# A change to a kernel

A Trainium2 kernel in raw Bass. Each change is traced through the code before it is run; then its result is given, and at the end why.

## The inputs

From the reference program:

~~~python
kernel_name = 'mk_vit_tower_cls_d2_tok_img512_r4_6244b1'
~~~

The reference program's inputs, by name, type and shape:

~~~text
x: float32 [32, 3, 64, 64]
cls_tok: float32 [1, 1, 128]
L0_tok_W: float32 [128, 768]
L0_tok_b: float32 [128]
L0_attn_wq: complex64 [8, 16, 16]
L0_attn_wk: complex64 [8, 16, 16]
L0_attn_wv: complex64 [8, 16, 16]
L0_attn_w1: complex64 [128, 128]
L0_attn_w2: complex64 [128, 128]
L0_attn_gn_scale: float32 [128]
L0_attn_gn_bias: float32 [128]
L0_ffn_gate_w: float32 [8, 128]
L0_ffn_gate_b: float32 [8]
L0_ffn_sw1: float32 [2, 512, 128]
L0_ffn_sb1: float32 [2, 512]
L0_ffn_sw2: float32 [2, 128, 512]
L0_ffn_sb2: float32 [2, 128]
L0_ffn_rw1: float32 [8, 512, 128]
L0_ffn_rb1: float32 [8, 512]
L0_ffn_rw2: float32 [8, 128, 512]
L0_ffn_rb2: float32 [8, 128]
L1_attn_w_qkv: float32 [128, 1536]
L1_attn_b_qkv: float32 [1536]
L1_attn_th1: float32 [8, 8]
L1_attn_th2: float32 [8, 8]
L1_attn_w_out: float32 [512, 128]
L1_attn_b_out: float32 [128]
L1_ffn_Wg: float32 [128, 32]
L1_ffn_W1: float32 [32, 128, 128]
L1_ffn_b1: float32 [32, 128]
L1_ffn_W2: float32 [32, 128, 128]
L1_ffn_b2: float32 [32, 128]
~~~

## The kernel

This version passes the check below. Parts that the changes do not touch are left out, as marked.

~~~python
from contextlib import ExitStack
import numpy as np
import concourse.bass as bass
from concourse import mybir
F32 = mybir.dt.float32
I32 = mybir.dt.int32
U32 = mybir.dt.uint32
F32R = mybir.dt.float32r
BF16 = mybir.dt.bfloat16
ALU = mybir.AluOpType
ACT = mybir.ActivationFunctionType
AX = mybir.AxisListType
B, S, D = 32, 17, 128
T = B * S
IMGS = 7
GT = IMGS * S
G = -(-T // GT)
KC = 6
H, E16 = 8, 16
EA, FF, FC = 10, 512, 4
NS = 2
ER = EA - NS
BS = 128
NB = (2 * T + ER * (BS - 1)) // BS
QUADS = NB // 4
REGION = 1024
REGION_BITS = 10
ROOMS = 64 * BS
RW = D + 4
SPARE = 16 * BS
RING = 3
WRING = 8
NX = 8
STEPS = 4
WIDE = FF + FC + FC * D
SHARED_BANKS = (6, 7, 6, 7, 6)
DH = 64
HALF = T // 2
NEAR = 2 * GT
PARTS = (slice(0, NEAR), slice(NEAR, T))
QK_BANKS = ((0, 1, 2, 3), (4, 5, 2, 3))
HC = 4
EM = 32
CAP = int(np.ceil(1.25 * 2 * T / EM))
PAIRS = EM // 2
ROOM = 64
TAKEN = 48
WHOLE = 112
WHOLE_LAST = 64
STRIDE = 1024
SPARE_ROOM = 5 * BS
PIECES = ((0, 2), (2, 8), (8, PAIRS))
LAST = G - 1
BY_POW = 2
FILLS = 17
ROUTER_BANK = (0, 1, 0, 1, 5)
TURN_BANK = (5, 0, 4, 0)
FILL_BANK = (7, None, 0, 2)
VG_BANKS = (5, 6, 7, 5, 6)
V_BANKS = (7, 6)
EPS = 1e-5
def rows(g):
    return min(GT, T - g * GT)
def cols(g):
    return slice(g * GT, g * GT + rows(g))
def build(nc, dram, out):
    with ExitStack() as ctx:
        def sb(name, shape, dt=F32):
            return ctx.enter_context(nc.sbuf_tensor(name, shape, dt))
        def sb_in(scope, name, shape, dt=F32):
            return scope.enter_context(nc.sbuf_tensor(name, shape, dt))
        def sem(name):
            return ctx.enter_context(nc.semaphore(name))
        ps = ctx.enter_context(nc.psum_tensor("ps", [128, 8, 512], F32))
        ident = sb("ident", [128, 128])
        gate_w = sb("gate_w", [128, ER])
        gate_b = sb("gate_b", [1, ER])
        iota = sb("iota", [GT, EM])
        route_c = sb("route_c", [GT, STEPS + ER * ER + NX])
        room_base = sb("room_base", [1, ER + EM], BF16)
        zeros = sb("zeros", [128, 5 * RW])
        eps_col = sb("eps_col", [GT, 1])
        warm = sb("warm", [1, 1])
        sb2_all = sb("sb2_all", [GT, NS, D])
        pair_ids = sb("pair_ids", [GT, 2 * G], I32)
        spare_row = sb("spare_row", [128, NB], U32)
        result_row = sb("result_row", [128, NB], U32)
        xm = sb("xm", [128, G, 2, RW])
        ln_std = sb("ln_std", [GT, G])
        ones_row = sb("ones_row", [NS, 128])
        b1_cols = sb("b1_cols", [128, NS * FC])
        b2_all = sb("b2_all", [128, ER, D])
        one = sb("one", [128, 1])
        filler = sb("filler", [128, 512], BF16)
        minus_half = sb("minus_half", [GT, 1])
        ln_var = sb("ln_var", [GT, G])
        w_qkv = sb("w_qkv", [128, 3 * H * DH])
        b_qk = sb("b_qk", [128, 8])
        b_v = sb("b_v", [GT, H * DH])
        th1 = sb("th1", [GT, H * H])
        th2 = sb("th2", [HC * S, 2, H])
        sel_m = sb("sel_m", [GT, S])
        w_out = sb("w_out", [128, 4, D])
        b_out = sb("b_out", [GT, D])
        block = sb("block", [GT, GT])
        block_scaled = sb("block_scaled", [GT, GT])
        router_w = sb("router_w", [128, EM])
        before = sb("before", [GT, GT], BF16)
        ones = sb("ones", [GT, GT], BF16)
        moe_b1 = sb("moe_b1", [128, EM])
        h = sb("h", [GT, G, D])
        xn = sb("xn", [GT, G, D])
        xT = sb("xT", [128, T])
        bn = sb("bn", [GT, G, 6])
        mv = sb("mv", [GT, G, 2])
        ln_rstd = sb("ln_rstd", [GT, G])
        top8 = sb("top8", [GT, G, 8])
        top_i = sb("top_i", [GT, G, 8], U32)
        first2 = sb("first2", [GT, G, 2, ER], BF16)
        either = sb("either", [GT, G, ER], BF16)
        room_of = sb("room_of", [GT, 4, ER])
        room = sb("room", [128, G, 2], U32)
        over = sb("over", [GT, ER, STEPS])
        n_blocks = sb("n_blocks", [GT, ER])
        n_before = sb("n_before", [GT, ER, ER])
        start_at = sb("start_at", [GT, ER])
        past = sb("past", [1, NX, ER - 1])
        past_room = sb("past_room", [1, NX, ER - 1])
        room_step = sb("room_step", [1, ER - 1])
        room_sum = sb("room_sum", [1, NX])
        block_of = sb("block_of", [1, NX], I32)
        room_at = sb("room_at", [1, NX], I32)
        top_e = sb("top_e", [GT, G, 8])
        e_sum = sb("e_sum", [GT, G])
        pair_w = sb("pair_w", [GT, G, 2])
        marks2 = sb("marks2", [GT, G, 2, EM], BF16)
        place_of = sb("place_of", [GT, 2, EM])
        slot_rank = sb("slot_rank", [GT, G, 2])
        first_slot = sb("first_slot", [GT, G, 2])
        own_slot = sb("own_slot", [GT, G, 2])
        slot = sb("slot", [128, G, 2], U32)
        gap = sb("gap", [GT, G, 2])
        gap_sum = sb("gap_sum", [GT, G])
        pair_w2 = sb("pair_w2", [GT, G, 2])
        carried = sb("carried", [GT, G])
        fallback = sb("fallback", [GT, G])
        kept = sb("kept", [GT, G])
        result_row2 = sb("result_row2", [128, PAIRS], U32)
        mix_w = sb("mix_w", [GT, H, H, S])
        mix2_w = sb("mix2_w", [HC * S, 2, H, S])
# ... lines 151 to 233 left out
        embed_done = sem("embed_done")
        xn_ready = sem("xn_ready")
        var_ready = sem("var_ready")
        rstd_ready = sem("rstd_ready")
# ... lines 238 to 313 left out
        proj1_done = sem("proj1_done")
        h_joined = sem("h_joined")
        h_biased = sem("h_biased")
        rooms2_zero = sem("rooms2_zero")
        rank2_done = sem("rank2_done")
        slot_ready = sem("slot_ready")
        gap_ready = sem("gap_ready")
        gap_exp = sem("gap_exp")
        scattered2 = sem("scattered2")
        x2_loaded = [sem(f"x2_loaded{p}") for p in range(len(PIECES))]
        x2_turned = sem("x2_turned")
# ... lines 325 to 336 left out
        rooms = nc.dram_tensor("rooms", (ROOMS, RW), F32).ap()
        rooms2 = nc.dram_tensor("rooms2", (EM * STRIDE, RW), F32).ap()
        o_rows = nc.dram_tensor("o_rows", (SPARE + 2 * T, D), F32).ap()
# ... lines 340 to 343 left out
        def whole(g):
            return WHOLE if g < LAST else WHOLE_LAST
        def pair_rows():
            return o_rows[SPARE:, :].rearrange("(t k) d -> t (k d)", k=2)
        def load_main(eng, tile, loaded_sem, g):
            n = whole(g)
            eng.dma_start(tile[0:n, g, :, :].rearrange("p k d -> p (k d)"),
                          pair_rows()[g * GT:g * GT + n]).then_inc(loaded_sem, 16)
        def load_rest(eng, tile, rest_sem):
            eng.dma_start(tile[WHOLE:GT, 0:LAST, :, :].rearrange("p g k d -> p g (k d)"),
                          pair_rows()[0:LAST * GT].rearrange("(g p) c -> p g c", p=GT)[WHOLE:GT]).then_inc(rest_sem, 16)
            eng.dma_start(tile[WHOLE_LAST:rows(LAST), LAST, :, :].rearrange("p k d -> p (k d)"),
                          pair_rows()[LAST * GT + WHOLE_LAST:T]).then_inc(rest_sem, 16)
        def here(eng, *names):
            for n in names:
                eng.wait_ge(loaded[n], landed[n])
        def halves(ap):
            return ap.rearrange("p (a n) -> p a n", a=2)
        @blk.sync
        def _(sp):
            def load(name, dst, src):
                sp.dma_start(dst, src).then_inc(loaded[name], 16)
# ... lines 366 to 418 left out
            for g in range(G):
                load_main(sp, o_tok, o_loaded[g], g)
            sp.wait_ge(xn_ready, 3 * G)
            load("m1", m1[:], dram["m1"])
            load("m2", m2[:], dram["m2"])
# ... lines 424 to 427 left out
            sp.wait_ge(xb2_zero, 1)
            sp.wait_ge(scattered2, 16 * 2 * G)
            for p, (first, past_) in enumerate(PIECES):
                for half in range(2):
# ... lines 432 to 444 left out
        def _(pool):
            def load(name, dst, src):
                pool.dma_start(dst, src).then_inc(loaded[name], 16)
# ... lines 448 to 463 left out
            def rstd(nth, groups=range(G)):
                for g in groups:
                    pool.wait_ge(var_ready, nth * G + g + 1)
                    nc.gpsimd.tensor_tensor(ln_rstd[:, g:g + 1], ln_var[:, g:g + 1], minus_half[:],
                                            ALU.pow).then_inc(rstd_ready, 1)
# ... lines 469 to 473 left out
            def gates(g):
                n = rows(g)
                pool.wait_ge(silu_ready, g + 1)
                nc.gpsimd.tensor_tensor(gate_s[0:n, g, :], gate[0:n, g, :], gn_scale[0:n, :],
                                        ALU.mult).then_inc(gates_ready, 1)
                nc.gpsimd.tensor_tensor(gate_o[0:n, g, :], gate[0:n, g, :], gn_bias[0:n, :],
                                        ALU.mult).then_inc(gates_ready, 1)
# ... lines 481 to 488 left out
            def spread_rows(b):
                pool.wait_ge(block_out, b + 1)
                nc.gpsimd.indirect_dma_start(
                    o_rows[:], bass.IndirectOffsetOnAxis(ap=result_row[:, b:b + 1], axis=0),
                    o_sb[:, b, :], None).then_inc(o_scattered, 16)
# ... lines 494 to 516 left out
            here(pool, "b_out")
            pool.wait_ge(xn_ready, 3 * G)
            nc.gpsimd.tensor_tensor(h[:], h[:], b_out[:].unsqueeze(1).to_broadcast([GT, G, D]), ALU.add).then_inc(h_biased, 1)
            def scatter2(g):
                n = rows(g)
                pool.wait_ge(slot_ready, g + 1)
                pool.wait_ge(xn_ready, 3 * G + g + 1)
                for k in range(2):
                    if k == 1:
                        pool.wait_ge(xm_ready, G + g + 1)
                    nc.gpsimd.indirect_dma_start(
                        rooms2[:], bass.IndirectOffsetOnAxis(ap=slot[:, g, k:k + 1], axis=0),
                        xm[:, g, k, :], None).then_inc(scattered2, 16)
            def spread_rows2(j):
                past_ = ROOM + TAKEN
                pool.wait_ge(o2_ready, j + 1)
                nc.gpsimd.indirect_dma_start(
                    o_rows[:], bass.IndirectOffsetOnAxis(ap=result_row2[0:past_, j:j + 1], axis=0),
                    o2_sb[0:past_, j, :], None).then_inc(o2_scattered, 16)
# ... lines 536 to 542 left out
        def _(act):
            def turn_out(layer, groups=range(G)):
                for g in groups:
                    act.wait_ge(xn_turned, layer * G + g + 1)
                    nc.scalar.copy(xT[:, cols(g)], ps[:, TURN_BANK[layer] + g % 2, 0:rows(g)]).then_inc(xT_ready, 1)
# ... lines 548 to 559 left out
            def values_out0(g):
                n = rows(g)
                act.wait_ge(vg_done, g + 1)
                nc.scalar.copy(vg[0:n, g, :], ps[0:n, VG_BANKS[g], 0:2 * D + E16]).then_inc(vg_out, 1)
                nc.scalar.activation(gate[0:n, g, :], ps[0:n, VG_BANKS[g], 2 * D:3 * D],
                                     ACT.Silu).then_inc(silu_ready, 1)
            def heads_out(g):
                if g >= 2:
                    act.wait_ge(yc_done, g - 1)
                act.wait_ge(y_done, g + 1)
                nc.scalar.copy(yT_raw[:, g % 2, :, 0:rows(g)],
                               ps[:, 4, 0:2 * GT].rearrange("p (j n) -> p j n", j=2)[:, :, 0:rows(g)]
                               ).then_inc(yT_out, 1)
            def squares(g):
                n = rows(g)
                act.wait_ge(yc_done, g + 1)
                nc.scalar.activation(sq[0:n, g % 2, :, 0:E16], ps[0:n, 5, 0:D].rearrange("p (h e) -> p h e", h=H), ACT.Square,
                                     scale=E16 ** -0.5).then_inc(sq_ready, 1)
            def head_root(g):
                n = rows(g)
                act.wait_ge(gn_inv_ready, g + 1)
                own = slice(g * H, (g + 1) * H)
                nc.scalar.activation(gn_rstd[0:n, own], gn_inv[0:n, own], ACT.Sqrt).then_inc(grstd_ready, 1)
            def z_out(g):
                act.wait_ge(z_turned, g + 1)
                nc.scalar.copy(zT[:, cols(g)], ps[:, 6, 0:rows(g)]).then_inc(zT_ready, 1)
            def deviation(g, nth=1):
                act.wait_ge(aggr_ready, nth * G + g + 1)
                nc.scalar.activation(ln_std[:, g:g + 1], mv[:, g, 1:2], ACT.Sqrt, bias=eps_col[:, 0:1]).then_inc(std_ready, 1)
            def second_copy(g, nth=1):
                act.wait_ge(xn_ready, nth * G + g + 1)
                act.wait_ge(ids_ready, 1)
                nc.scalar.copy(xm[0:rows(g), g, 1, 0:D], xm[0:rows(g), g, 0, 0:D]).then_inc(xm_ready, 1)
            def tokens_out(g):
                turn_out(1, range(g, g + 1))
# ... lines 595 to 655 left out
            def tokens2_out(g):
                turn_out(2, range(g, g + 1))
# ... lines 658 to 674 left out
            def probs_out(g):
                bank = 5 if g < LAST else 2
                act.wait_ge(p_turned, g + 1)
                nc.scalar.copy(pT[:, g % 2, :, 0:rows(g)],
                               ps[0:HC * S, bank, 0:256].rearrange("p (c n) -> p c n", c=2)[:, :, 0:rows(g)]
                               ).then_inc(pT_ready, 1)
            def exponents(g):
                n = rows(g)
                act.wait_ge(mix_read, g + 1)
                nc.scalar.activation(sm_e[0:n, g % 2], sm_e[0:n, g % 2], ACT.Exp).then_inc(sme_ready, 1)
            def attn_out(g, p):
                n = rows(g)
                act.wait_ge(attn_turned, 2 * g + p + 1)
                nc.scalar.copy(attnT[0:n, g % 2, p, :, 0:n],
                               ps[0:n, 4 + 3 * p, 0:4 * GT].rearrange("p (c n) -> p c n", c=4)[:, :, 0:n]
                               ).then_inc(attnT_ready, 1)
            def attended_out(g):
                act.wait_ge(pv_done, g + 1)
                nc.scalar.copy(aoT[:, g % 2, :, 0:rows(g)],
                               ps[:, 3, 0:4 * GT].rearrange("p (c n) -> p c n", c=4)[:, :, 0:rows(g)]
                               ).then_inc(ao_ready, 1)
            def deviation3(g):
                act.wait_ge(aggr_ready, 3 * G + g + 1)
                nc.scalar.activation(ln_std[:, g:g + 1], mv[:, g, 1:2], ACT.Sqrt, bias=eps_col[:, 0:1]).then_inc(std_ready, 1)
            def router_out(g):
                act.wait_ge(xn_turned, 3 * G + g + 1)
                nc.scalar.copy(xT[:, cols(g)], ps[:, ROUTER_BANK[g], 0:rows(g)]).then_inc(xT_ready, 1)
# ... lines 702 to 739 left out
            second_copy(4, 3)
            act.wait_ge(gap_ready, 1)
            nc.scalar.activation(gap[:], gap[:], ACT.Exp).then_inc(gap_exp, 1)
            here(act, "moe_b1")
            def rectified(j):
                act.wait_ge(up2_done, j + 1)
                for half in range(2):
                    e = 2 * j + half
                    at = 2 * ROOM * half + ROOM * half
                    nc.scalar.activation(hid2[:, e, :], ps[:, 2 + j % 2, at:at + ROOM],
                                         ACT.Relu, bias=moe_b1[:, e:e + 1]).then_inc(hid2_ready, 1)
# ... lines 751 to 762 left out
        def _(dve):
            steps = [0]
            def step(ins):
                steps[0] += 1
                ins.then_inc(dve_step, 1)
                dve.wait_ge(dve_step, steps[0])
            def stats(nth, g):
                dve.wait_ge(h_joined, nth * G + g + 1)
                nc.vector.bn_stats(bn[:, g, :], h[:, g, :]).then_inc(stats_ready, 1)
            def aggregate(nth, g):
                dve.wait_ge(stats_ready, nth * G + g + 1)
                nc.vector.bn_aggr(mv[:, g, :], bn[:, g, :]).then_inc(aggr_ready, 1)
            def variance(nth, g):
                dve.wait_ge(aggr_ready, nth * G + g + 1)
                nc.vector.tensor_scalar(ln_var[:, g:g + 1], mv[:, g, 1:2], EPS, None,
                                        ALU.add).then_inc(var_ready, 1)
            def normalise(nth, g):
                dve.wait_ge(rstd_ready, max(nth - 1, 0) * G + g + 1)
                nc.vector.tensor_scalar(xn[:, g, :], h[:, g, :], mv[:, g, 0:1], ln_rstd[:, g:g + 1],
                                        ALU.subtract, ALU.mult).then_inc(xn_ready, 1)
            def layernorm(nth, join):
                for t in range(G + 4):
                    if t < G:
                        join(t).then_inc(h_joined, 1)
                    for late, piece in ((1, stats), (2, aggregate), (3, variance), (4, normalise)):
                        if 0 <= t - late < G:
                            piece(nth, t - late)
            nc.vector.memset(filler[:], 1.0).then_inc(filler_ready, 1)
            dve.wait_ge(zeroed, 1)
            def embedded(g):
                dve.wait_ge(embed_done, g + 1)
                return nc.vector.tensor_copy(h[0:rows(g), g, :], ps[0:rows(g), g, 0:D])
# ... lines 795 to 816 left out
            def heads(ap):
                return ap.rearrange("p (h e) -> p h e", h=H)
# ... lines 819 to 828 left out
            def scale_heads(g):
                n = rows(g)
                dve.wait_ge(yc_gated, g + 1)
                dve.wait_ge(grstd_ready, g + 1)
                nc.vector.tensor_tensor(heads(z[0:n, g, :]), heads(z[0:n, g, :]),
                                        gn_rstd[0:n, g * H:(g + 1) * H].unsqueeze(2).to_broadcast([n, H, E16]),
                                        ALU.mult).then_inc(z_scaled, 1)
            def retained(g):
                n = rows(g)
                dve.wait_ge(ret_done, g + 1)
                nc.vector.tensor_tensor(h[0:n, g, :], ps[0:n, 7, 0:D], h[0:n, g, :], ALU.add).then_inc(h_joined, 1)
            def root_inverse(g, nth=1):
                dve.wait_ge(std_ready, g + 1)
                nc.vector.reciprocal(ln_rstd[:, g:g + 1], ln_std[:, g:g + 1]).then_inc(var_ready, 1)
            def normalised(g, nth=1):
                n = rows(g)
                dve.wait_ge(var_ready, nth * G + g + 1)
                nc.vector.tensor_scalar(xm[0:n, g, 0, 0:D], h[0:n, g, :], mv[0:n, g, 0:1], ln_rstd[0:n, g:g + 1],
                                        ALU.subtract, ALU.mult).then_inc(xn_ready, 1)
            def pick(g):
                n = rows(g)
                dve.wait_ge(logits_done, g + 1)
                own = ps[0:n, 2 + g % 2, 0:ER]
                step(nc.vector.max(top8[0:n, g, :], own))
                nc.vector.max_index(top_i[0:n, g, :], top8[0:n, g, :], own).then_inc(picks_ready, 1)
            def mark(g, count):
                n = rows(g)
                own = slice(g, g + count)
                shape = [n, count, 2, ER]
                dve.wait_ge(picks_ready, g + count)
                nc.vector.tensor_tensor(first2[0:n, own], iota[0:n, 0:ER].unsqueeze(1).unsqueeze(1).to_broadcast(shape),
                                        top_i[0:n, own, 0:2].unsqueeze(3).to_broadcast(shape),
                                        ALU.is_equal).then_inc(pick_marked, count)
                dve.wait_ge(pick_marked, g + count)
                nc.vector.tensor_tensor(either[0:n, own], first2[0:n, own, 0, :], first2[0:n, own, 1, :],
                                        ALU.add).then_inc(first2_ready, count)
            def place(g, count):
                n = rows(g)
                dve.wait_ge(room_done, g + count)
                at = ps[0:n, 4, 0:count * ER].rearrange("p (g e) -> p g e", e=ER).unsqueeze(2).to_broadcast([n, count, 2, ER])
                step(nc.vector.tensor_tensor(room_of[0:n, 0:2 * count].rearrange("p (g k) e -> p g k e", k=2),
                                             first2[0:n, g:g + count], at, ALU.mult))
                with nc.allow_low_precision(reason="whole numbers below 2**24"):
                    if g + count == G:
                        m = rows(LAST)
                        nc.vector.tensor_reduce(room[0:m, LAST, :], room_of[0:m, 2 * count - 2:2 * count],
                                                AX.X, ALU.add).then_inc(room_ready, 1)
                        count = count - 1
                    nc.vector.tensor_reduce(room[0:n, g:g + count, :].rearrange("p g k -> p (g k)"), room_of[0:n, 0:2 * count],
                                            AX.X, ALU.add).then_inc(room_ready, count)
            here(dve, "iota", "gate_w")
            decayed(0)
# ... lines 881 to 949 left out
            def turned_out(b):
                dve.wait_ge(xb_turned, b + 1)
                nc.vector.tensor_copy(xbT[:, b, :], ps[:, 2 + b % 2, 0:BS]).then_inc(xbT_ready, 1)
                nc.vector.tensor_tensor(result_row[:, b:b + 1], xb[:, b, D:D + 1].bitcast(U32), spare_row[:, b:b + 1], ALU.max)
            def shared_joined(g):
                n = rows(g)
                dve.wait_ge(shared_done, g + 1)
                nc.vector.tensor_tensor(h[0:n, g, :], ps[0:n, SHARED_BANKS[g], 0:D], h[0:n, g, :],
                                        ALU.add).then_inc(shared_added, 1)
# ... lines 959 to 987 left out
            def experts_joined(g):
                n = rows(g)
                dve.wait_ge(o_loaded[g], 16)
                dve.wait_ge(o_rest_loaded, 32)
                dve.wait_ge(shared_added, g + 1)
                nc.vector.scalar_tensor_tensor(h[0:n, g, :], o_tok[0:n, g, 0, :], pair_w[0:n, g, 0:1], h[0:n, g, :],
                                               ALU.mult, ALU.add).then_inc(first_added, 1)
            def pair_joined(g):
                n = rows(g)
                dve.wait_ge(first_added, g + 1)
                nc.vector.scalar_tensor_tensor(h[0:n, g, :], o_tok[0:n, g, 1, :], pair_w[0:n, g, 1:2],
                                               h[0:n, g, :], ALU.mult, ALU.add).then_inc(h_joined, 1)
            experts_joined(0)
            pair_joined(0)
# ... lines 1002 to 1015 left out
            def values_out(g):
                n = rows(g)
                dve.wait_ge(v_done, g + 1)
                nc.vector.tensor_tensor(v1[0:n, g, :], ps[0:n, V_BANKS[g % 2], :], b_v[0:n, :],
                                        ALU.add).then_inc(v_out, 1)
# ... lines 1021 to 1038 left out
            def weights_sum(g):
                n = rows(g)
                dve.wait_ge(sme_ready, g + 1)
                step(nc.vector.tensor_reduce(sm_sum[0:n, g % 2], sm_e[0:n, g % 2], AX.X, ALU.add))
            def weights_divided(g):
                n = rows(g)
                step(nc.vector.reciprocal(sm_sum[0:n, g % 2], sm_sum[0:n, g % 2]))
                nc.vector.tensor_tensor(sm_p[0:n, g % 2], sm_e[0:n, g % 2],
                                        sm_sum[0:n, g % 2].unsqueeze(2).to_broadcast([n, H, S]),
                                        ALU.mult).then_inc(smp_ready, 1)
            def attended(g):
                n = rows(g)
                if g == 0:
                    dve.wait_ge(h_biased, 1)
                dve.wait_ge(proj1_done, g + 1)
                nc.vector.tensor_tensor(h[0:n, g, :], ps[0:n, 6, 0:D], h[0:n, g, :],
                                        ALU.add).then_inc(h_joined, 1)
                stats(3, g)
            def masked(g, p):
# ... lines 1058 to 1068 left out
            def normalised3(g):
# ... lines 1070 to 1075 left out
                nc.vector.tensor_scalar(xm[0:n, g, 0, 0:D], h[0:n, g, :], mv[0:n, g, 0:1], ln_rstd[0:n, g:g + 1],
                                        ALU.subtract, ALU.mult).then_inc(xn_ready, 1)
            def pick2(g):
                n = rows(g)
                dve.wait_ge(logits_done, G + g + 1)
                own = ps[0:n, ROUTER_BANK[g], GT:GT + EM]
                step(nc.vector.max(top8[0:n, g, :], own))
                nc.vector.max_index(top_i[0:n, g, :], top8[0:n, g, :], own).then_inc(picks_ready, 1)
            def mark2(g):
                n = rows(g)
                shape = [n, 2, EM]
                dve.wait_ge(picks_ready, G + g + 1)
                nc.vector.tensor_tensor(marks2[0:n, g], iota[0:n].unsqueeze(1).to_broadcast(shape),
                                        top_i[0:n, g, 0:2].unsqueeze(2).to_broadcast(shape),
                                        ALU.is_equal).then_inc(pick_marked, 1)
# ... lines 1091 to 1158 left out
            nc.vector.tensor_tensor(gap[:], top8[:, :, 0:2], top8[:, :, 0:1].to_broadcast([GT, G, 2]),
                                    ALU.subtract).then_inc(gap_ready, 1)
            dve.wait_ge(gap_exp, 1)
            pair_shape = [GT, G, 2]
# ... lines 1163 to 1185 left out
            def pair_biased(j):
                dve.wait_ge(down2_done, j + 1)
                nc.vector.tensor_tensor(o2_sb[:, j, :], ps[:, 4 + j % 2, 0:D], moe_b2[:, j, :], ALU.add).then_inc(o2_ready, 1)
# ... lines 1189 to 1194 left out
            def first_pair(g):
                n = rows(g)
                dve.wait_ge(o2_loaded[g], 16)
                dve.wait_ge(o2_rest_loaded, 32)
                nc.vector.scalar_tensor_tensor(h[0:n, g, :], o2_tok[0:n, g, 0, :], pair_w2[0:n, g, 0:1], h[0:n, g, :],
                                               ALU.mult, ALU.add).then_inc(first_paired, 1)
# ... lines 1201 to 1209 left out
        def _(pe):
            def mm(out_, lhsT, rhs, first=True, last=True):
                return nc.tensor.matmul(out_, lhsT, rhs, start=first, stop=last)
            def turn(ready, base, src, turned, evacuated, after=False, bank=5, banks=2, groups=range(G), between=None,
                     fill_bank=None):
                for g in groups:
                    n = rows(g)
                    pe.wait_ge(ready, base[g])
                    if g >= banks or after:
                        pe.wait_ge(evacuated[0], evacuated[1] + max(g + 1 - banks, 0))
                    nc.tensor.transpose(ps[0:src.shape[2], bank + g % banks, 0:n], src[0:n, g, :],
                                        ident[0:n, 0:n]).then_inc(turned, 1)
                    if between is not None and g >= 1:
                        between(g - 1)
                    if fill_bank is not None and g < G - 1:
                        fill(2, fill_bank)
            def turn_tokens(layer, groups=range(G), between=None):
                turn(xn_ready, [layer * G + g + 1 for g in range(G)], xn, xn_turned, (xT_ready, layer * G),
                     bank=TURN_BANK[layer], banks=2, groups=groups, between=between, fill_bank=FILL_BANK[layer])
            def fill(count, bank):
                for _ in range(count):
                    mm(ps[:, bank, :], filler[:, 0:128], filler[:])
            pe.wait_ge(filler_ready, 1)
            fill(6, 7)
            here(pe, "patch_w")
            for c in range(KC - 1):
                pe.wait_ge(patches_loaded[c], 16)
                for g in range(G):
                    mm(ps[0:rows(g), g, 0:D], patchesT[:, c, cols(g)], patch_w[:, c, :], c == 0, False)
            here(pe, "embed_ind", "embed_rows")
            pe.wait_ge(patches_loaded[KC - 1], 16)
            for g in range(G):
                n = rows(g)
                mm(ps[0:n, g, 0:D], patchesT[:, KC - 1, cols(g)], patch_w[:, KC - 1, :], False, False)
                mm(ps[0:n, g, 0:D], embed_ind[:, 0:n], embed_rows[:], False, True).then_inc(embed_done, 1)
            here(pe, "ident")
            fill(4, 7)
            turn_tokens(0)
            here(pe, "w_proj")
            pe.wait_ge(xT_ready, G)
            for u in range(6):
                if u >= 2:
                    pe.wait_ge(q_out if u % 2 else proj_out, u // 2)
                for a in range(2):
                    last = mm(ps[:, 2 * (u % 2) + a, 0:HALF], w_proj[:, u, :], xT[:, a * HALF:(a + 1) * HALF])
                last.then_inc(proj_done, 1)
            here(pe, "w_vg")
            def values_gates(g):
                if g >= 3:
                    pe.wait_ge(silu_ready, g - 2)
                mm(ps[0:rows(g), VG_BANKS[g], 0:3 * D], xT[:, cols(g)], w_vg[:]).then_inc(vg_done, 1)
            def scores(g):
                n = rows(g)
                for r in range(4):
                    own = slice(32 * r, 32 * r + 32)
                    if g >= 1:
                        pe.wait_ge(s_out, 4 * (g - 1) + r + 1)
                    for j in range(2):
                        dst = ps[0:n, r, 0:4 * GT].rearrange("p (j a n) -> p j a n", j=2, a=2)[:, j, :, 0:n]
                        last = mm(dst, kT[own, j, cols(g)], qT0[own, j, :, cols(g)])
                    last.then_inc(s_done, 1)
            def retain(g):
                n = rows(g)
                pe.wait_ge(vg_out, g + 1)
                pe.wait_ge(s_out, 4 * g + 4)
                if g >= 1:
                    pe.wait_ge(yT_out, g)
                for j in range(2):
                    for a in range(2):
                        for r in range(4):
                            at = a * D + (4 * j + r) * E16
                            last = mm(ps[32 * r:32 * r + 32, 4, j * GT:j * GT + n],
                                      vg[0:n, g, at:at + 32], sd[0:n, g % 2, r, j, a, 0:n], a == 0, a == 1)
                last.then_inc(y_done, 1)
            def centre(g):
                n = rows(g)
                pe.wait_ge(yT_out, g + 1)
                if g == 0:
                    here(pe, "centre_w")
                    pe.wait_ge(silu_ready, 4)
                else:
                    pe.wait_ge(yc_gated, g)
                for j in range(2):
                    last = mm(ps[0:n, 5, j * (D // 2):(j + 1) * (D // 2)], yT_raw[:, g % 2, j, 0:n], centre_w[:])
                last.then_inc(yc_done, 1)
            def turn_z(g):
                n = rows(g)
                pe.wait_ge(gates_ready, 2 * g + 2)
                if g == 0:
                    pe.wait_ge(silu_ready, G)
                else:
                    pe.wait_ge(zT_ready, g)
                mm(ps[0:D, 6, 0:n], gate_o[0:n, g, :], ident[0:n, 0:n], True, False)
                pe.wait_ge(z_scaled, g + 1)
                mm(ps[0:D, 6, 0:n], z[0:n, g, :], ident[0:n, 0:n], False, True).then_inc(z_turned, 1)
            def turn_x(g):
                n = rows(g)
                pe.wait_ge(xn_ready, G + g + 1)
                if g >= 2:
                    pe.wait_ge(xT_ready, G + g - 1)
                elif g == 0:
                    pe.wait_ge(s_out, 4 * G)
                nc.tensor.transpose(ps[0:D, g % 2, 0:n], xm[0:n, g, 0, 0:D], ident[0:n, 0:n]).then_inc(xn_turned, 1)
            def retention_out(g):
                n = rows(g)
                pe.wait_ge(zT_ready, g + 1)
                if g == 0:
                    here(pe, "w_ret_out")
                else:
                    pe.wait_ge(h_joined, G + g)
                mm(ps[0:n, 7, 0:D], zT[:, cols(g)], w_ret_out[:]).then_inc(ret_done, 1)
            def first_logits(g):
                if g >= 2:
                    pe.wait_ge(picks_ready, g - 1)
                dst = ps[0:rows(g), 2 + g % 2, 0:ER]
                mm(dst, ones_row[0:1, 0:rows(g)], gate_b[:], True, False)
                pe.wait_ge(xT_ready, G + g + 1)
                mm(dst, xT[:, cols(g)], gate_w[:], False, True).then_inc(logits_done, 1)
            def rooms_of(g, count):
                n = rows(g)
                pe.wait_ge(yT_out, G)
                if g >= 1:
                    pe.wait_ge(room_ready, g)
                pe.wait_ge(first2_ready, g + count)
                for own in range(g, g + count):
                    dst = ps[0:n, 4, (own - g) * ER:(own - g + 1) * ER]
                    mm(dst, ones[0:1, 0:n], room_base[:, 0:ER], True, False)
                    for f in range(own):
                        mm(dst, ones[:, 0:n], either[:, f, :], False, False)
                    last = mm(dst, before[0:n, 0:n], either[0:n, own, :], False, True)
                last.then_inc(room_done, count)
            def counts():
                for f in range(G):
                    n = rows(f)
                    last = mm(ps[0:GT, 5, 0:ER], ones[0:n, :], either[0:n, f, :], f == 0, f == G - 1)
                last.then_inc(counts_done, 1)
            values_gates(0)
            pe.wait_ge(proj_out, 3)
            pe.wait_ge(q_out, 3)
            scores(0)
            values_gates(1)
            values_gates(2)
            scores(1)
            values_gates(3)
            retain(0)
            scores(2)
            values_gates(4)
            retain(1)
            centre(0)
            scores(3)
            retain(2)
            centre(1)
            scores(4)
            retain(3)
            turn_z(0)
            centre(2)
            retention_out(0)
            retain(4)
            turn_z(1)
            centre(3)
            retention_out(1)
            turn_z(2)
            centre(4)
            here(pe, "gate_w", "gate_b", "before", "ones", "room_base")
            pe.wait_ge(zeroed, 1)
            turn_x(0)
            retention_out(2)
            turn_z(3)
            first_logits(0)
            retention_out(3)
            turn_x(1)
            turn_z(4)
            first_logits(1)
            retention_out(4)
            turn_x(2)
            rooms_of(0, 1)
            first_logits(2)
            turn_x(3)
            rooms_of(1, 2)
            first_logits(3)
            turn_x(4)
            first_logits(4)
            def shared_up(e, c):
                if e or c >= 2:
                    pe.wait_ge(hid_ready, e * FC + (c - 1))
                for a in range(2):
                    last = mm(ps[:, 2 * (c % 2) + a, 0:HALF], w1_s[:, e, c * 128:(c + 1) * 128],
                              xT[:, a * HALF:(a + 1) * HALF])
                last.then_inc(up_done, 1)
            def shared_down(g, experts=range(NS)):
                n = rows(g)
                dst = ps[0:n, SHARED_BANKS[g], 0:D]
                if g >= 2:
                    pe.wait_ge(shared_added, g - 1)
                for e in experts:
                    pe.wait_ge(hid_ready, FC * (e + 1))
                    for c in range(FC):
                        last = mm(dst, hid_s[:, e, c, cols(g)], w2_s[:, e, c, :], e == 0 and c == 0,
                                  e == NS - 1 and c == FC - 1)
                if NS - 1 in experts:
                    last.then_inc(shared_done, 1)
            def turn_block(b):
                pe.wait_ge(xb_loaded[b % ER], 16 * (b // ER + 1))
                if b >= 2:
                    pe.wait_ge(xbT_ready, b - 1)
                nc.tensor.transpose(ps[:, 2 + b % 2, 0:BS], xb[:, b, 0:D], ident[:]).then_inc(xb_turned, 1)
            def block_ups(b):
                pe.wait_ge(xbT_ready, b + 1)
                pe.wait_ge(w_landed[b % WRING], 16 * (b // WRING + 1))
                if b >= 2:
                    pe.wait_ge(block_hid, FC * (b - 1))
                for c in range(FC):
                    last = mm(ps[:, b % 2, c * BS:(c + 1) * BS],
                              w_ring[:, b % WRING, c * 128:(c + 1) * 128],
                              xbT[:, b, :])
                last.then_inc(block_up, 1)
            def block_downs(b):
                pe.wait_ge(block_hid, FC * (b + 1))
                if b >= 2:
                    pe.wait_ge(block_out, b - 1)
                for c in range(FC):
                    last = mm(ps[:, 4 + b % 2, 0:D], hid_b[:, b % RING, c, :],
                              w_ring[:, b % WRING, FF + FC + c * D:FF + FC + (c + 1) * D], c == 0, c == FC - 1)
                last.then_inc(block_down, 1)
            pe.wait_ge(xT_ready, 2 * G)
            pe.wait_ge(shared_loaded, 32)
            shared_up(0, 0)
            rooms_of(3, 2)
            counts()
            for c in range(1, FC):
                shared_up(0, c)
            for c in range(FC):
                shared_up(1, c)
            shared_down(0, (0,))
            pe.wait_ge(hid_ready, NS * FC)
            pe.wait_ge(tables_ready, 1)
            turn_block(0)
            turn_block(1)
            shared_down(0, (1,))
            turn_block(2)
            block_ups(0)
            for b in range(NB):
                if b + 1 < NB:
                    block_ups(b + 1)
                if b + 3 < NB:
                    turn_block(b + 3)
                block_downs(b)
            for g in range(1, G):
                shared_down(g)
            def values(g):
                if g >= 2:
                    pe.wait_ge(v_out, g - 1)
                mm(ps[0:rows(g), V_BANKS[g % 2], :], xT[:, cols(g)], w_qkv[:, 2 * H * DH:]).then_inc(v_done, 1)
            def turn_xn(g):
                turn(xn_ready, [2 * G + f + 1 for f in range(G)], xn, xn_turned, (xT_ready, 2 * G),
                     bank=TURN_BANK[2], groups=(g,))
            def queries_keys(part, units):
                own = PARTS[part]
                for u in units:
                    if 8 * part + u >= 4:
                        pe.wait_ge(qk_out, 8 * part + u - 3)
                    col = u // 2 if u % 2 == 0 else 4 + u // 2
                    mm(ps[:, QK_BANKS[part][u % 4], 0:own.stop - own.start], w_qkv[:, col * 128:(col + 1) * 128],
                       xT[:, own]).then_inc(qk_done, 1)
            here(pe, "w_qkv", "w_out")
            turn_xn(0)
            pe.wait_ge(shared_added, G)
            pe.wait_ge(xT_ready, 2 * G + 1)
            values(0)
            turn_xn(1)
            pe.wait_ge(xT_ready, 2 * G + 2)
            queries_keys(0, (0, 1))
            turn_xn(2)
            queries_keys(0, (2, 3))
            values(1)
            queries_keys(0, (4,))
            turn_xn(3)
            queries_keys(0, (5, 6, 7))
            turn_xn(4)
            values(2)
            pe.wait_ge(xT_ready, 3 * G)
            queries_keys(1, range(4))
            def dots(g):
                n = rows(g)
                if g >= 1:
                    pe.wait_ge(dots_out, 2 * g)
                for c in range(4):
                    for p in range(2):
                        last = mm(ps[0:n, p, c * GT:c * GT + n], k1T[64 * p:64 * p + 64, c, cols(g)],
                                  qT[64 * p:64 * p + 64, c, cols(g)])
                        if c == 3:
                            last.then_inc(dots_done, 1)
            def mix(g):
                n = rows(g)
                pe.wait_ge(dots_out, 2 * g + 2)
                if g >= 1:
                    pe.wait_ge(mix_read, g)
                for hh in range(H):
                    last = mm(ps[0:n, 2, 0:H * S], dots_m[0:n, g % 2, hh % 2, hh // 2, 0:n],
                              mix_w[0:n, hh].rearrange("p g m -> p (g m)"), hh == 0, hh == H - 1)
                last.then_inc(mix_done, 1)
            def turn_probs(g):
                n = rows(g)
                bank = 5 if g < LAST else 2
                pe.wait_ge(smp_ready, g + 1)
                if 1 <= g < LAST:
                    pe.wait_ge(attn_ready, 2 * g)
                flat = sm_p[0:n, g % 2].rearrange("p h m -> p (h m)")
                for c in range(2):
                    last = nc.tensor.transpose(ps[0:HC * S, bank, c * 128:c * 128 + n],
                                               flat[:, c * HC * S:(c + 1) * HC * S], ident[0:n, 0:n])
                last.then_inc(p_turned, 1)
            def mix2(g):
                n = rows(g)
                bank = 5 if g < LAST else 2
                pe.wait_ge(pT_ready, g + 1)
                for c in range(2):
                    last = mm(ps[0:n, bank, 0:H * S], pT[:, g % 2, c, 0:n],
                              mix2_w[:, c].rearrange("p h m -> p (h m)"), c == 0, c == 1)
                last.then_inc(mix2_done, 1)
            def turn_attn(g, p):
                n = rows(g)
                pe.wait_ge(attn_ready, 2 * g + p + 1)
                if g >= 1:
                    pe.wait_ge(attnT_ready, 2 * g + p - 1)
                elif p == 0:
                    pe.wait_ge(v_out, G)
                for i in range(4):
                    last = nc.tensor.transpose(ps[0:n, 4 + 3 * p, i * GT:i * GT + n],
                                               attn[0:n, g % 2, 4 * p + i, 0:n], ident[0:n, 0:n])
                last.then_inc(attn_turned, 1)
            def attend(g):
                n = rows(g)
                pe.wait_ge(attnT_ready, 2 * g + 2)
                if g >= 1:
                    pe.wait_ge(ao_ready, g)
                for hh in range(H):
                    last = mm(ps[64 * (hh % 2):64 * (hh % 2) + 64, 3, (hh // 2) * GT:(hh // 2) * GT + n],
                              v1[0:n, g, hh * DH:(hh + 1) * DH], attnT[0:n, g % 2, hh // 4, hh % 4, 0:n])
                last.then_inc(pv_done, 1)
            def project(g):
                n = rows(g)
                pe.wait_ge(ao_ready, g + 1)
                if g >= 1:
                    pe.wait_ge(h_joined, 3 * G + g)
                for c in range(4):
                    last = mm(ps[0:n, 6, 0:D], aoT[:, g % 2, c, 0:n], w_out[:, c, :], c == 0, c == 3)
                last.then_inc(proj1_done, 1)
            def router_turn(g):
                n = rows(g)
                pe.wait_ge(xn_ready, 3 * G + g + 1)
                if g < 2:
                    pe.wait_ge(dots_out, 2 * G)
                elif g < LAST:
                    pe.wait_ge(slot_ready, g - 1)
                else:
                    pe.wait_ge(attn_ready, 2 * LAST)
                nc.tensor.transpose(ps[0:D, ROUTER_BANK[g], 0:n], xm[0:n, g, 0, 0:D], ident[0:n, 0:n]).then_inc(xn_turned, 1)
            def router_logits(g):
                if g == 0:
                    here(pe, "router_w")
                pe.wait_ge(xT_ready, 3 * G + g + 1)
                mm(ps[0:rows(g), ROUTER_BANK[g], GT:GT + EM], xT[:, cols(g)], router_w[:]).then_inc(logits_done, 1)
            def slot_ranks(g):
                n = rows(g)
                dst = ps[0:n, ROUTER_BANK[g], GT + EM:GT + 2 * EM]
                pe.wait_ge(picks_ready, G + g + 1)
                mm(dst, ones[0:1, 0:n], room_base[:, ER:], True, False)
                for f in range(g):
                    for k in range(2):
                        mm(dst, ones[:, 0:n], marks2[:, f, k, :], False, False)
                pe.wait_ge(pick_marked, G + g + 1)
                for k in range(2):
                    last = mm(dst, before[0:n, 0:n], marks2[0:n, g, k, :], False, k == 1)
                last.then_inc(rank2_done, 1)
            pe.wait_ge(qk_out, 8)
            dots(0)
            queries_keys(1, range(4, 8))
            dots(1)
            pe.wait_ge(qk_out, 16)
            pe.wait_ge(mixw_ready, 2)
            mix(0)
            values(3)
            values(4)
            mix(1)
            turn_probs(0)
            dots(2)
            mix2(0)
            mix(2)
            turn_probs(1)
            turn_attn(0, 0)
            turn_attn(0, 1)
            dots(3)
            mix2(1)
            attend(0)
            mix(3)
            turn_probs(2)
            project(0)
            turn_attn(1, 0)
            turn_attn(1, 1)
            dots(4)
            mix2(2)
            attend(1)
            mix(4)
            router_turn(0)
            project(1)
            turn_attn(2, 0)
            router_logits(0)
            turn_probs(3)
            turn_attn(2, 1)
            mix2(3)
            slot_ranks(0)
            attend(2)
            turn_attn(3, 0)
            turn_probs(4)
            project(2)
            router_turn(1)
            turn_attn(3, 1)
            router_logits(1)
            mix2(4)
            attend(3)
            router_turn(2)
            slot_ranks(1)
            turn_attn(4, 0)
            router_logits(2)
            turn_attn(4, 1)
            project(3)
            attend(4)
            slot_ranks(2)
            project(4)
            router_turn(3)
            router_logits(3)
            slot_ranks(3)
            router_turn(4)
            router_logits(4)
            slot_ranks(4)
            here(pe, "m1", "m2")
            pe.wait_ge(h_joined, 4 * G)
            fill(FILLS, 6)
            def pair_turned(j):
                for p, (first, past_) in enumerate(PIECES):
                    if j == first:
                        pe.wait_ge(x2_loaded[p], 32)
                if j >= 2:
                    pe.wait_ge(x2T_ready, j - 1)
                nc.tensor.transpose(ps[:, j % 2, 0:2 * ROOM], xb2[:, j, 0:D], ident[:]).then_inc(x2_turned, 1)
            def pair_up(j):
                pe.wait_ge(x2T_ready, j + 1)
                if j >= 2:
                    pe.wait_ge(hid2_ready, 2 * (j - 1))
                for half in range(2):
                    last = mm(ps[:, 2 + j % 2, 2 * ROOM * half:2 * ROOM * (half + 1)], m1[:, 2 * j + half, :], x2T[:, j, :])
                last.then_inc(up2_done, 1)
            def pair_down(j):
                pe.wait_ge(hid2_ready, 2 * (j + 1))
                if j >= 2:
                    pe.wait_ge(o2_ready, j - 1)
                for half in range(2):
                    last = mm(ps[ROOM * half:ROOM * (half + 1), 4 + j % 2, 0:D], hid2[:, 2 * j + half, :], m2[:, 2 * j + half, :])
                last.then_inc(down2_done, 1)
            pair_turned(0)
            pair_turned(1)
            pair_up(0)
            for j in range(PAIRS):
                if j + 2 < PAIRS:
                    pair_turned(j + 2)
                if j + 1 < PAIRS:
                    pair_up(j + 1)
                pair_down(j)
def lay_out(i):
    f = np.float32
    a = {}
    x = i["x"].reshape(B, 3, 4, 16, 4, 16).transpose(1, 3, 5, 0, 2, 4).reshape(3 * 256, B, 16)
    xp = np.zeros((3 * 256, B, S), f)
    xp[:, :, 1:] = x
    a["patchesT"] = xp.reshape(KC, 128, T).transpose(1, 0, 2)
    a["patch_w"] = i["L0_tok_W"].T.reshape(KC, 128, D).transpose(1, 0, 2)
    a["embed_rows"] = np.stack([i["L0_tok_b"], i["cls_tok"].reshape(D)])
    is_cls = (np.arange(GT) % S == 0)
    a["embed_ind"] = np.stack([~is_cls, is_cls]).astype(f)
    a["ident"] = np.eye(128, dtype=f)
    def parts(w):
        return w.view(f).reshape(*w.shape, 2)
    wq, wk, wv = (parts(i["L0_attn_" + n]) for n in ("wq", "wk", "wv"))
    proj = np.zeros((128, 3, 2, 4, 2, E16), f)
    vgw = np.zeros((128, 3, H, E16), f)
    for hh in range(H):
        r = slice(hh * E16, (hh + 1) * E16)
        for p in range(2):
            proj[r, 0, hh // 4, hh % 4, p] = wk[hh, :, :, p]
            proj[r, 1, hh // 4, hh % 4, p] = wq[hh, :, :, p]
            proj[r, 2, hh // 4, hh % 4, p] = wq[hh, :, :, 1 - p]
            vgw[r, p, hh] = wv[hh, :, :, p]
    vgw[:, 2] = parts(i["L0_attn_w1"])[:, :, 0].reshape(128, H, E16)
    a["w_proj"] = proj.reshape(128, 6, 128)
    a["w_vg"] = vgw.reshape(128, 3 * D)
    a["w_ret_out"] = parts(i["L0_attn_w2"])[:, :, 0]
    a["sign"] = np.where(np.arange(128) % 32 < E16, 1, -1).astype(f)[:, None]
    a["gn_scale"], a["gn_bias"] = i["L0_attn_gn_scale"], i["L0_attn_gn_bias"]
    gammas = (1.0 - np.exp(np.linspace(np.log(1.0 / 512.0), np.log(1.0 / 32.0), H))).astype(f)
    at = np.arange(GT)
    same = at[:, None] // S == at[None, :] // S
    late = at[None, :] - at[:, None]
    dec = [np.where(same & (late >= 0), g.astype(np.float64) ** np.maximum(late, 0), 0.0) for g in gammas]
    a["decay"] = np.stack(dec).astype(f).reshape(2, 4, GT, GT).transpose(2, 1, 0, 3)
    centre = np.zeros((4, 2, E16, 4, E16), f)
    for r in range(4):
        centre[r, 0, :, r] = np.eye(E16, dtype=f) - f(1.0 / E16)
    a["centre_w"] = centre.reshape(128, D // 2)
    a["gate_w"] = i["L0_ffn_gate_w"].T
    a["gate_b"] = i["L0_ffn_gate_b"][None]
    less = np.arange(ER)[None, :] < np.arange(ER)[:, None]
    a["route_c"] = np.broadcast_to(np.concatenate(
        [BS * np.arange(1, STEPS + 1), less.reshape(-1), BS * np.arange(1, NX + 1)]).astype(f), (GT, STEPS + ER * ER + NX))
    a["room_base"] = np.concatenate([REGION * np.arange(ER), STRIDE * np.arange(EM)]).astype(f)[None]
    a["pair_ids"] = np.ascontiguousarray(
        (SPARE + np.arange(2)[None, None, :] + 2 * (GT * np.arange(G)[None, :, None] + at[:, None, None])).astype(np.int32).reshape(
            GT, 2 * G))
    last = np.arange(128)[:, None] >= np.repeat([rows(g) for g in range(G)], 2)[None]
    spare = np.zeros((128, 2 * G), np.uint32)
    spare[last] = np.arange(last.sum())
    a["room"] = spare + np.uint32(SPARE_ROOM)
    a["slot"] = spare + np.uint32(SPARE_ROOM)
    a["spare_row"] = (np.arange(128)[:, None] + BS * np.arange(NB)[None]).astype(np.uint32)
    a["iota"] = np.broadcast_to(np.arange(EM, dtype=f), (GT, EM))
    a["w1_s"] = i["L0_ffn_sw1"].transpose(2, 0, 1)
    a["w2_s"] = i["L0_ffn_sw2"].reshape(NS, D, FC, 128).transpose(3, 0, 2, 1)
    a["b1_cols"] = i["L0_ffn_sb1"].reshape(NS * FC, 128).T
    a["w_routed"] = np.concatenate(
        [i["L0_ffn_rw1"].transpose(2, 0, 1), i["L0_ffn_rb1"].reshape(ER, FC, 128).transpose(2, 0, 1),
         i["L0_ffn_rw2"].reshape(ER, D, FC, 128).transpose(3, 0, 2, 1).reshape(128, ER, FC * D)], axis=2)
    a["b2_all"] = i["L0_ffn_rb2"].reshape(ER * D)
    a["sb2_all"] = i["L0_ffn_sb2"].reshape(-1)
    a["w_qkv"] = i["L1_attn_w_qkv"]
# ... lines 1744 to 1760 left out
def kernel(**inputs):
# ... lines 1762 to 1765 left out
    dram = {k: nc.dram_tensor("in_" + k, v.shape, mybir.dt.from_np(v.dtype), kind="ExternalInput").ap()
            for k, v in arrays.items()}
    out = nc.dram_tensor("out_h", (T, D), F32, kind="ExternalOutput").ap()
# ... lines 1769 to 1772 left out
~~~

## The check

Each version is built for the chip and then run in the instruction-level simulator with its race detector on. The run must end, and the outputs must be finite and agree with the reference within bounds. A version can fail by a data race, a semaphore race, a deadlock, NaN or inf, wrong values, a read of memory that it has not written, or a refusal by the build. The simulator fills memory that was never written with NaN and refuses most reads of bytes that still belong to an earlier tile.

## Change 1, to the kernel above

~~~diff
--- before.py
+++ after.py
@@ -52,7 +52,9 @@
 PIECES = ((0, 2), (2, 8), (8, PAIRS))
 LAST = G - 1
 BY_POW = 2
-FILLS = 17
+TAIL_FILLS = (3, 1, 2, 2, 1)
+ROUTER_FILLS = (1, 2)
+SORT_FILLS = ((0, 5), (2 * G - 2, 4), (2 * G, 9))
 ROUTER_BANK = (0, 1, 0, 1, 5)
 TURN_BANK = (5, 0, 4, 0)
 FILL_BANK = (7, None, 0, 2)
@@ -1304,11 +1306,12 @@
                 mm(ps[0:D, 6, 0:n], z[0:n, g, :], ident[0:n, 0:n], False, True).then_inc(z_turned, 1)
             def turn_x(g):
                 n = rows(g)
-                pe.wait_ge(xn_ready, G + g + 1)
                 if g >= 2:
                     pe.wait_ge(xT_ready, G + g - 1)
                 elif g == 0:
                     pe.wait_ge(s_out, 4 * G)
+                fill(TAIL_FILLS[g], g % 2)
+                pe.wait_ge(xn_ready, G + g + 1)
                 nc.tensor.transpose(ps[0:D, g % 2, 0:n], xm[0:n, g, 0, 0:D], ident[0:n, 0:n]).then_inc(xn_turned, 1)
             def retention_out(g):
                 n = rows(g)
@@ -1330,6 +1333,8 @@
                 pe.wait_ge(yT_out, G)
                 if g >= 1:
                     pe.wait_ge(room_ready, g)
+                if g == 1:
+                    fill(3, 4)
                 pe.wait_ge(first2_ready, g + count)
                 for own in range(g, g + count):
                     dst = ps[0:n, 4, (own - g) * ER:(own - g + 1) * ER]
@@ -1472,11 +1477,14 @@
                     mm(ps[:, QK_BANKS[part][u % 4], 0:own.stop - own.start], w_qkv[:, col * 128:(col + 1) * 128],
                        xT[:, own]).then_inc(qk_done, 1)
             here(pe, "w_qkv", "w_out")
+            fill(12, 0)
             turn_xn(0)
+            fill(2, 0)
             pe.wait_ge(shared_added, G)
             pe.wait_ge(xT_ready, 2 * G + 1)
             values(0)
             turn_xn(1)
+            fill(2, 0)
             pe.wait_ge(xT_ready, 2 * G + 2)
             queries_keys(0, (0, 1))
             turn_xn(2)
@@ -1637,15 +1645,22 @@
             attend(4)
             slot_ranks(2)
             project(4)
+            fill(1, 7)
             router_turn(3)
+            fill(ROUTER_FILLS[0], 7)
             router_logits(3)
+            fill(ROUTER_FILLS[1], 7)
             slot_ranks(3)
             router_turn(4)
+            fill(ROUTER_FILLS[0], 7)
             router_logits(4)
+            fill(ROUTER_FILLS[1], 7)
             slot_ranks(4)
             here(pe, "m1", "m2")
-            pe.wait_ge(h_joined, 4 * G)
-            fill(FILLS, 6)
+            for rows_gone, count in SORT_FILLS:
+                if rows_gone:
+                    pe.wait_ge(scattered2, 16 * rows_gone)
+                fill(count, 7)
             def pair_turned(j):
                 for p, (first, past_) in enumerate(PIECES):
                     if j == first:
~~~

### Trace

1. The diff, hunk by hunk.
 - Constants: `FILLS` goes. `TAIL_FILLS`, `ROUTER_FILLS` and `SORT_FILLS` come. G = 5, so `SORT_FILLS` is ((0, 5), (8, 4), (10, 9)).
 - `turn_x`: the `xn_ready` wait moves below the bank waits, and `fill(TAIL_FILLS[g], g % 2)` writes bank 0 or 1.
 - `rooms_of`: `fill(3, 4)` at g == 1, bank 4.
 - Before and between `turn_xn(0)`, `values(0)` and `queries_keys`: fills of 12, 2 and 2 into bank 0.
 - Router tail: fills into bank 7 around `router_turn`, `router_logits` and `slot_ranks` for g = 3, 4.
 - End: the wait `h_joined >= 4 * G` and the bank 6 fill go. Fills into bank 7 come, with waits on `scattered2` at 128 and 160.

2. What one fill does. `mm(ps[:, bank, :], filler[:, 0:128], filler[:])` overwrites all 128 partitions and 512 columns, 2 KiB each, with start and stop set. The operands are bf16 in SBUF, 128 columns stationary and 512 moving, and the output is one PSUM bank, so the shape is legal. `filler` was set by the DVE, and `pe.wait_ge(filler_ready, 1)` precedes every fill. So each bank must hold nothing live and have no reader in flight.

3. `turn_x`, g = 0, bank 0. Could a score still be read there? `pe.wait_ge(s_out, 4 * G)` stands before the fill, and 20 is the count `scores` itself uses for the last group's four banks. The body of `decayed` is left out, but its signal is the one `scores` uses for bank reuse. g = 1, bank 1: the same wait has already run on PE. Projection reads ended at `proj_out` 3 and `q_out` 3.

4. `turn_x`, later trips. g = 2 waits `xT_ready` >= 6, which is `turn_out(1)` for g = 0 having copied bank 0. g = 3 waits 7 for bank 1; g = 4 waits 8 for bank 0. The logits lie in banks 2 and 3. The moved `xn_ready` wait guards only the SBUF source `xm`, and it still stands before the transpose. Closed.

5. `rooms_of(1, 2)`, bank 4. `place(0, 1)` reads bank 4 in a `step`, whose `dve_step` wait precedes the reduction that raises `room_ready`. `pe.wait_ge(room_ready, g)` with g = 1 stands before the fill. The earlier reader `heads_out` is covered by `yT_out` >= 5. Does the fill leave bits that spoil the sums? Each group opens with `mm(dst, ones[0:1, 0:n], room_base[:, 0:ER], True, False)`, and the Trainium skill's PSUM page says a first matmul clears the bits and overwrites. Closed.

6. Bank 0 before `turn_xn(0)`. NB = 1560 // 128 = 12. The last `block_ups` into bank 0 is b = 10. `block_downs(11)` waited `block_hid` >= 48, so all twelve hidden blocks have left banks 0 and 1. `shared_down` uses banks 6 and 7, `turn_xn` 4 and 5, and `values(0)` bank 7. The next bank 0 result is unit 0 of `queries_keys(0, (0, 1))`, issued on PE after all three fills and starting with first=True. No result is lost.

7. Bank 7 in the router tail. Its last result is `turn_attn(4, 1)`, in bank 4 + 3 = 7, read by `attn_out(4, 1)`. `attend(4)` waits `attnT_ready` >= 10 before `project(4)`, and the first new fill follows that. `values` used bank 7 earlier; `v_out` >= 5 was awaited in `turn_attn(0, 0)`. `ROUTER_BANK` holds only 0, 1 and 5. No later printed instruction reads bank 7, so these writes collide with nothing shown.

8. The removed wait `h_joined >= 20`. It kept bank 6 clear of `attended(4)`, and the new fills leave bank 6 alone. Does it guard `pair_turned`, banks 0 and 1? `x2_loaded` comes from SP loads that follow `sp.wait_ge(scattered2, 16 * 2 * G)`, and the scatters wait `slot_ready` 1 to 5. The ranks in banks 0, 1 and 5 feed those slots; `place2` and `slots_in` are left out. Bank 2 is bounded by `attn_ready`, bank 3 by `ao_ready` >= 5, bank 4 by `attnT_ready`. No printed access was held by the removed wait alone.

9. Deadlock through the new waits? The scatters need `slot_ready` 5, `xn_ready` 20 and `xm_ready` 10. PE's last contribution is `slot_ranks(4)`, issued before the loop. 160 = 16 × 10 DMAs, the total SP awaits too. Both counts can be reached.

10. Which increments meet `scattered2 >= 128`? `scatter2` issues two DMAs per group, each `.then_inc(scattered2, 16)`, ten in all on one semaphore. Pool waits `slot_ready`, `xn_ready` and, for k = 1, `xm_ready`. No printed line makes it wait for `scattered2` between DMAs. For g = 4 it needs only `slot_ready` 5, `xn_ready` 20 and `xm_ready` 10, none of which says that the g = 3 rows have landed.

11. So at the wait for 128, DMAs 7, 8, 9 and 10 can be in flight together. The Trainium skill's DMA page says a semaphore counts sixteen engines finishing independently, that completion is not FIFO per issuing engine, and that with two DMAs in flight on one semaphore a later one's completions can fill the earlier one's count. 128 may thus be the first eight DMAs, or seven and parts of the ninth and tenth.

12. Does some order close this? Sharing the Pool queue orders issue, not landing. The wait at 160 is different: it is the full total, so only all ten can meet it. The other printed DMA waits of this kind have a semaphore per piece or await a total: `o_loaded[g]` 16, `o_rest_loaded` 32, `x2_loaded[p]` 32, `patches_loaded[c]` 16. The wait at 128 is a partial count over unordered increments.

13. Does it harm data? Only four bank 7 fills follow it before the full wait, so values do not depend on it. The fault is in the semaphore itself: different increments can meet the wait, and the detector is on. Whether it treats one Pool queue's completions as ordered is the remaining doubt.

14. Weighing. Every new PSUM write is closed by a printed wait, the waits can all be met, and no value depends on a fill. The one thing left open is `pe.wait_ge(scattered2, 16 * 8)`, an intermediate count over ten DMAs that nothing orders. The forecast is a semaphore race there, with a pass as the alternative if the queue's completions count as ordered.

Verdict before the run: it fails with a semaphore race (chance of passing: 37 in 100).

### Result

The version failed with a semaphore race.

~~~text
SemaphoreRace: PE (I-3084) waits for semaphore $228 scattered2 >= 128, which can be met by Pool (I-510) (incremented it to 16), Pool (I-514) (incremented it to 32), Pool (I-519) (incremented it to 48), Pool (I-523) (incremented it to 64), Pool (I-528) (incremented it to 80), Pool (I-532) (incremented it to 96), Pool (I-537) (incremented it to 112), Pool (I-541) (incremented it to 128) and also by Pool (I-519) (incremented it to 48), Pool (I-523) (incremented it to 64), Pool (I-528) (incremented it to 80), Pool (I-532) (incremented it to 96), Pool (I-537) (incremented it to 112), Pool (I-541) (incremented it to 128), Pool (I-546) (incremented it to 144), Pool (I-550) (incremented it to 160): on hardware the wait may pass after either.
~~~

## Trying a fix

Steps 10 to 12 found it: PE's `scattered2 >= 128` counts I-510 to I-541, yet the two last-group DMAs, I-546 and I-550, can stand in for I-510 and I-514. The repair orders that pair behind the first eight landings, without another semaphore.

~~~diff
--- before.py
+++ after.py
@@ -524,4 +524,6 @@
                 pool.wait_ge(slot_ready, g + 1)
                 pool.wait_ge(xn_ready, 3 * G + g + 1)
+                if g == LAST:
+                    pool.wait_ge(scattered2, 16 * 2 * LAST)
                 for k in range(2):
                     if k == 1:
~~~

Pool's new wait is for 16 * 2 * 4 = 128, all that was issued before it. I-546 and I-550 then come after every increment PE counts, so only one set can meet its wait. The eight earlier DMAs need nothing from the last group, so no deadlock follows. The last scatter may start later. The remaining risk is a second fault in left-out readers of the filled banks, or left-out calls of `scatter2`. Chance of passing: 89 in 100.

The patched version passed the check.

The run confirms that the added Pool wait ends the race at PE's 128 wait with every fill kept; it was not run on a chip. The fault is cured with more order than the data needs: the last group's two scatters no longer overlap the first eight. Giving that pair its own semaphore, awaited by SP and PE as well, would be another way; it was not run. That `scatter2` is called in group order rests on left-out lines.

## Why change 1 failed

The rule comes from the message and agrees with the Trainium skill's DMA page: a wait on a partial total is ambiguous while DMAs in flight share the semaphore. It is safe once each uncounted increment is ordered after the counted ones or after the wait itself. Before the change, the printed wait on `scattered2` was SP's, which took the full total.

On a chip the 128 wait could pass early too, but it releases only `fill(count, 7)`, whose results no later printed line reads, and a full wait follows. By the code, only the checker objects; not run on a chip.

The trace in hindsight. The forecast was right. Steps 10 to 12 decided it: ten DMAs that nothing orders and a partial count.

Step 6 is false: "NB = 1560 // 128 = 12". T = 32 × 17 = 544, so NB = (1088 + 8 × 127) // 128 = 2104 // 128 = 16. The last `block_ups` into bank 0 is b = 14, not "b = 10", and `block_downs(15)` waits `block_hid` >= 64, not "48". The bank 0 conclusion survives. Step 3 names the wrong function: `scores(4)` waits `s_out` for at most 4 × 3 + 3 + 1 = 16, and the count 20 is the one in `retain(4)`; its conclusion stands. Step 12 claims too much of the other waits: `xb_loaded[b % ER]` and `w_landed[b % WRING]` await 16 first and 32 for block b + 8 on the same semaphore, and the lines that would order those DMAs are left out.

The result settles step 13's doubt: one Pool queue's completions do not count as ordered. Step 3 rested on `decayed` and step 8 on `place2` and `slots_in`, all left out.

To carry over. When a wait is added on a semaphore that several DMAs or engines raise, check whether the awaited count is the full total of all that may be in flight. If it is a partial count, see that every increment it does not count is ordered after the wait or after the increments that it counts.
